# A change to a kernel

A Trainium2 kernel in Tile for eight cores. Each change is traced through the code before it is run; then its result is given, and at the end why.

## The inputs

From the reference program:

~~~python
kernel_name = 'mk_sandwich_d1_jaxref_r4_a0256f'
_drawn_inputs = setup_float32
def setup_float32(seed: int=0):
    np.random.seed(seed)
    _w = jnp.asarray
    def _L0_attn_setup():
        import jax, jax.numpy as jnp
        import numpy as np
        B, T, HID = (16, 128, 256)
        NH, NKV, D = (8, 4, 128)
        THETA = 10000.0
        def _rotate_half(x):
            x1, x2 = (x[..., :x.shape[-1] // 2], x[..., x.shape[-1] // 2:])
            return jnp.concatenate((-x2, x1), axis=-1)
        key = jax.random.key(0)
        k0, k1, k2, k3, k4 = jax.random.split(key, 5)
        s = 0.02
        return {'hidden_states': jax.random.normal(k0, (B, T, HID), dtype=jnp.float32), 'Wq': s * jax.random.normal(k1, (HID, NH * D), dtype=jnp.float32), 'Wk': s * jax.random.normal(k2, (HID, NKV * D), dtype=jnp.float32), 'Wv': s * jax.random.normal(k3, (HID, NKV * D), dtype=jnp.float32), 'Wo': s * jax.random.normal(k4, (NH * D, HID), dtype=jnp.float32)}
    _L0_attn_in = _L0_attn_setup()
    def _L0_ffn_setup():
        import jax, jax.numpy as jnp
        import numpy as np
        N_EXPERTS = 8
        TOP_K = 2
        D_MODEL = 256
        HIDDEN = 1024
        ROUTED_H = 256
        BATCH, SEQ = (2, 1024)
        key = jax.random.key(0)
        ks = jax.random.split(key, 8)
        std = 0.02
        return {'x': jax.random.normal(ks[0], (BATCH, SEQ, D_MODEL), dtype=jnp.float32), 'w12': std * jax.random.normal(ks[1], (N_EXPERTS, 2 * ROUTED_H, D_MODEL), dtype=jnp.float32), 'w3': std * jax.random.normal(ks[2], (N_EXPERTS, D_MODEL, ROUTED_H), dtype=jnp.float32), 'shared_w1': std * jax.random.normal(ks[3], (HIDDEN, D_MODEL), dtype=jnp.float32), 'shared_w2': std * jax.random.normal(ks[4], (HIDDEN, D_MODEL), dtype=jnp.float32), 'shared_w3': std * jax.random.normal(ks[5], (D_MODEL, HIDDEN), dtype=jnp.float32), 'router_w': std * jax.random.normal(ks[6], (N_EXPERTS, D_MODEL), dtype=jnp.float32), 'expert_bias': jnp.zeros((N_EXPERTS,), dtype=jnp.float32)}
    _L0_ffn_in = _L0_ffn_setup()
    _d = {'L0_attn_hidden_states': _L0_attn_in['hidden_states'], 'L0_attn_Wq': _L0_attn_in['Wq'], 'L0_attn_Wk': _L0_attn_in['Wk'], 'L0_attn_Wv': _L0_attn_in['Wv'], 'L0_attn_Wo': _L0_attn_in['Wo'], 'L0_ffn_w12': _L0_ffn_in['w12'], 'L0_ffn_w3': _L0_ffn_in['w3'], 'L0_ffn_shared_w1': _L0_ffn_in['shared_w1'], 'L0_ffn_shared_w2': _L0_ffn_in['shared_w2'], 'L0_ffn_shared_w3': _L0_ffn_in['shared_w3'], 'L0_ffn_router_w': _L0_ffn_in['router_w'], 'L0_ffn_expert_bias': _L0_ffn_in['expert_bias']}
    _x0 = _d['L0_attn_hidden_states']
    _d['L0_attn_hidden_states'] = jax.random.normal(jax.random.fold_in(jax.random.key(0), 1), (16, 512, 256), dtype=_x0.dtype)
    del _x0
    return _d
def setup_float32(seed=0):
    import zlib
    import numpy as np
    out = dict(_drawn_inputs(seed))
    spreads = {'L0_ffn_expert_bias': (0.0, 0.1)}
    factors = {}
    for name, (base, spread) in spreads.items():
        noise = np.random.default_rng([zlib.crc32(name.encode()), seed]).standard_normal(out[name].shape)
        drawn = base * np.exp(spread * noise) if base else spread * noise
        out[name] = jnp.asarray(drawn.astype(out[name].dtype))
    for name, factor in factors.items():
        out[name] = (out[name] * factor).astype(out[name].dtype)
    return out
def setup_inputs():
    return {k: jnp.asarray(v).astype(jnp.bfloat16) for k, v in setup_float32(0).items()}
~~~

## The kernel

This version passes the check below.

~~~python
from contextlib import ExitStack
import numpy as np
import ml_dtypes
import concourse.bass as bass
from concourse import mybir
from concourse.libnrt import PhysicalAddress, logical_to_physical_core_id
from concourse.replica_groups import get_dma_mask_from_physical
BF = mybir.dt.bfloat16
F = mybir.dt.float32
I32 = mybir.dt.int32
U32 = mybir.dt.uint32
ALU = mybir.AluOpType
ACT = mybir.ActivationFunctionType
ET = mybir.EngineType
AX = mybir.AxisListType
EPS = 1e-5
NH, NKV, T, HID, E = 8, 4, 512, 256, 8
SCALE = 1.0 / float(np.sqrt(128.0))
NT = 15
BAD_AT = 8191.5
def input_shard_spec():
    return {"L0_attn_hidden_states": (("core_a", "core_b", "hbm"), None, None)}
def bf16(a):
    return np.ascontiguousarray(a).astype(ml_dtypes.bfloat16)
def rope_tables():
    d = np.arange(64, dtype=np.float64) * 2.0 / 128.0
    inv = 1.0 / 10000.0**d
    ang = np.outer(inv, np.arange(T, dtype=np.float64))
    cos, sin = np.cos(ang), np.sin(ang)
    return np.stack([bf16(np.concatenate([cos, cos], 0)), bf16(np.concatenate([-sin, sin], 0))], 1)
def small_consts():
    return np.concatenate([bf16(np.eye(128)), bf16(np.triu(np.ones((128, 128)), 1)), bf16(np.ones((128, 128)))], 1)
def route_consts():
    row = np.concatenate([np.arange(8.0), np.arange(4) * 128.0, np.tril(np.ones((8, 8)), -1).ravel(), np.arange(15.0), [0.0]])
    return np.tile(row.astype(np.float32), (128, 1))
def kernel(tc, ins, outs):
    nc = tc.nc
    x = ins["L0_attn_hidden_states"][:, :, :].flatten_outer_dims()
    out = outs[0][:, :, :].flatten_outer_dims()
    cs_d = nc.inline_tensor(rope_tables(), name="ropecs")
    c_d = nc.inline_tensor(small_consts(), name="smallc")
    rc_d = nc.inline_tensor(route_consts(), name="routec")
    XS = [nc.dram_tensor(f"xslots{b}", [NT * 128, 256], BF) for b in range(2)]
    YS = [nc.dram_tensor(f"yslots{b}", [NT * 128, 256], BF) for b in range(2)]
    rx = nc.dram_tensor("rx", [7, 8, 128, 256], BF)
    es = ExitStack()
    with es:
        W = es.enter_context(tc.sbuf_pool(name="w", bufs=1))
        A = es.enter_context(tc.sbuf_pool(name="act", bufs=1))
        P = es.enter_context(tc.psum_pool(name="ps", bufs=1))
        att = ExitStack()
        Q = att.enter_context(tc.sbuf_pool(name="att", bufs=2))
        M = es.enter_context(tc.sbuf_pool(name="tmp", bufs=2, side="right"))
        def big(dt=F, n=1024):
            return P.tile([128, n], dt, name="big", tag="big", bufs=2)
        def sm(dt=F, n=512):
            return P.tile([128, n], dt, name="sm", tag="sm", bufs=4)
        es.enter_context(tc.manual_schedule(engines={ET.SP, ET.PE, ET.Pool, ET.DVE, ET.Activation}))
        xs = A.tile([128, 8, 256], BF, name="xs")
        xv = x.rearrange("(n p) d -> p n d", p=128)
        cst = W.tile([128, 384], BF, name="cst")
        wq = W.tile([128, 2, 1024], BF, name="wq")
        wk = W.tile([128, 2, 512], BF, name="wk")
        wv = W.tile([128, 2, 512], BF, name="wv")
        cs = W.tile([128, 2, T], BF, name="cs")
        wo = W.tile([128, 8, 256], BF, name="wo")
        rw = W.tile([8, 256], BF, name="rw")
        rc = W.tile([128, 92], F, name="rc")
        biasb = W.tile([128, 8], BF, name="biasb")
        nc.sync.dma_start(out=xs[:, 0:2, :], in_=xv[:, 0:2, :])
        nc.scalar.dma_start(out=xs[:, 2:4, :], in_=xv[:, 2:4, :])
        nc.sync.dma_start(out=wk[:], in_=ins["L0_attn_Wk"][:, :].rearrange("(k p) n -> p k n", p=128))
        nc.scalar.dma_start(out=cst[:], in_=c_d[:, :])
        nc.sync.dma_start(out=wq[:, :, 0:512], in_=ins["L0_attn_Wq"][:, 0:512].rearrange("(k p) n -> p k n", p=128))
        nc.sync.dma_start(out=wv[:], in_=ins["L0_attn_Wv"][:, :].rearrange("(k p) n -> p k n", p=128))
        nc.sync.dma_start(out=cs[:], in_=cs_d[:, :, :])
        nc.sync.dma_start(out=xs[:, 4:8, :], in_=xv[:, 4:8, :])
        nc.sync.dma_start(out=wq[:, :, 512:1024], in_=ins["L0_attn_Wq"][:, 512:1024].rearrange("(k p) n -> p k n", p=128))
        nc.sync.dma_start(out=rw[:], in_=ins["L0_ffn_router_w"][:, :])
        ident, upper, ones = cst[:, 0:128], cst[:, 128:256], cst[:, 256:384]
        cosT, sinT = cs[:, 0, :], cs[:, 1, :]
        w1T = W.tile([128, 2, 1024], BF, name="w1T")
        w2T = W.tile([128, 2, 1024], BF, name="w2T")
        w3T = W.tile([128, 8, 256], BF, name="w3T")
        rT = W.tile([128, 2, 16], BF, name="rT")
        weT = W.tile([128, 8, 1536], BF, name="weT")
        neghalf = W.tile([128, 8], F, name="neghalf")
        epst = W.tile([128, 8], F, name="epst")
        zero = W.tile([128, 256], BF, name="zero")
        warm = W.tile([128, 1], F, name="warm")
        nc.vector.memset(zero[:], 0.0)
        nc.vector.memset(epst[:], EPS)
        nc.vector.memset(neghalf[:], -0.5)
        nc.scalar.activation(out=warm[:], in_=epst[:, 0:1], func=ACT.Sqrt)
        pw = sm()
        for _ in range(18):
            nc.tensor.matmul(pw[:, 0:256], lhsT=zero[:, 0:128], rhs=zero[:], start=True, stop=True)
        vsb = Q.tile([128, 8, 4, 130], BF, name="vsb", bufs=1)
        nc.gpsimd.memset(vsb[:, :, :, 128:129], 1.0)
        def load_early():
            nc.sync.dma_start(out=wo[:], in_=ins["L0_attn_Wo"][:, :].rearrange("(k p) n -> p k n", p=128))
            nc.sync.dma_start_transpose(out=w1T[:], in_=ins["L0_ffn_shared_w1"][:, :])
            nc.sync.dma_start_transpose(out=w2T[:], in_=ins["L0_ffn_shared_w2"][:, :])
        def load_late():
            nc.sync.dma_start(out=rc[:], in_=rc_d[:, :])
            nc.sync.dma_start(out=biasb[:], in_=ins["L0_ffn_expert_bias"][:].rearrange("(o e) -> o e", o=1).broadcast_to([128, 8]))
            for b in range(2):
                nc.sync.dma_start(out=XS[b][:, :].rearrange("(n p) d -> p n d", p=128), in_=zero[:, None, :].broadcast_to([128, NT, 256]))
            nc.sync.dma_start_transpose(out=w3T[:], in_=ins["L0_ffn_shared_w3"][:, :])
            for e in range(8):
                nc.sync.dma_start_transpose(out=weT[:, e, 0:1024].rearrange("p (k h) -> p k h", k=2), in_=ins["L0_ffn_w12"][e, :, :])
                nc.sync.dma_start_transpose(out=weT[:, e, 1024:1536].rearrange("p (k h) -> p k h", k=2), in_=ins["L0_ffn_w3"][e, :, :])
        def rstd_of(var_ap, n, tag):
            ve = M.tile([128, n], F, name="ve", tag=f"ve{n}", bufs=4)
            nc.gpsimd.tensor_tensor(out=ve[:], in0=var_ap, in1=epst[:, 0:n], op=ALU.add)
            r = A.tile([128, n], F, name="rs" + tag)
            nc.gpsimd.tensor_tensor(out=r[:], in0=ve[:], in1=neghalf[:, 0:n], op=ALU.pow)
            return r
        def stats(src, mv_out):
            st = M.tile([128, 6], F, name="st", bufs=4)
            nc.vector.bn_stats(out=st[:], in_=src)
            nc.vector.bn_aggr(out=mv_out, in_=st[:])
        xT = A.tile([128, 2, 1024], BF, name="xT")
        qk = Q.tile([128, 2, 12, T], BF, name="qk", bufs=1)
        def ln_in(b):
            mv = A.tile([128, 4, 2], F, name=f"mv1_{b}")
            xh = Q.tile([128, 4, 256], BF, name="xh")
            rs = M.tile([128, 4], F, name="rs1")
            for n in range(4):
                stats(xs[:, 4 * b + n, :], mv[:, n, :])
                yield
            nc.scalar.activation(out=rs[:], in_=mv[:, :, 1], func=ACT.Sqrt, bias=epst[:, 0:1])
            nc.vector.reciprocal(out=rs[:], in_=rs[:])
            yield
            for hh in range(2):
                pt = sm(BF, 1024)
                for n in (2 * hh, 2 * hh + 1):
                    nc.vector.tensor_scalar(out=xh[:, n, :], in0=xs[:, 4 * b + n, :], scalar1=mv[:, n, 0:1], scalar2=rs[:, n : n + 1], op0=ALU.subtract, op1=ALU.mult)
                    for k in range(2):
                        o = k * 256 + (n - 2 * hh) * 128
                        nc.tensor.transpose(pt[:, o : o + 128], xh[:, n, k * 128 : (k + 1) * 128], ident)
                c0 = b * 512 + hh * 256
                nc.scalar.copy(out=xT[:, :, c0 : c0 + 256], in_=pt[:, 0:512].rearrange("p (k t) -> p k t", k=2))
                yield
        turning = []
        def turn_step():
            if turning:
                turning.pop(0)()
        def qk_chunk(b, c, pool_t2):
            p = big()
            for i in range(2):
                h = 2 * c + i
                for k in range(2):
                    wsrc = wq[:, k, h * 128 : (h + 1) * 128] if h < 8 else wk[:, k, (h - 8) * 128 : (h - 7) * 128]
                    nc.tensor.matmul(p[:, i * 512 : (i + 1) * 512], lhsT=wsrc, rhs=xT[:, k, b * 512 : (b + 1) * 512], start=(k == 0), stop=(k == 1))
            sl = slice(2 * c, 2 * c + 2)
            raw = Q.tile([128, 2, T], BF, name="raw", bufs=4)
            swp = Q.tile([128, 2, T], BF, name="swp", bufs=4)
            nc.scalar.copy(out=raw[:], in_=p[:].rearrange("p (i t) -> p i t", i=2))
            nc.sync.dma_start(out=swp[0:64], in_=raw[64:128])
            nc.sync.dma_start(out=swp[64:128], in_=raw[0:64])
            cb = cosT[:, None, :].broadcast_to([128, 2, T])
            sb = sinT[:, None, :].broadcast_to([128, 2, T])
            t1 = Q.tile([128, 2, T], BF, name="t1", bufs=4)
            t2 = Q.tile([128, 2, T], BF, name="t2", bufs=3)
            nc.vector.tensor_tensor(out=t1[:], in0=raw[:], in1=cb, op=ALU.mult)
            def second():
                eng = nc.gpsimd if pool_t2 else nc.vector
                eng.tensor_tensor(out=t2[:], in0=swp[:], in1=sb, op=ALU.mult)
            def both():
                nc.vector.tensor_tensor(out=qk[:, b, sl, :], in0=t1[:], in1=t2[:], op=ALU.add)
            def rest():
                second()
                both()
            if pool_t2:
                turning.extend([second, both])
            else:
                turning.append(rest)
        def v_tile(b, n):
            p = sm()
            for k in range(2):
                nc.tensor.matmul(p[:], lhsT=xT[:, k, (4 * b + n) * 128 : (4 * b + n + 1) * 128], rhs=wv[:, k, :], start=(k == 0), stop=(k == 1))
            nc.scalar.copy(out=vsb[:, 4 * b + n, :, 0:128], in_=p[:].rearrange("p (g d) -> p g d", g=4))
        def qkv(b):
            for ci, c in enumerate([4, 0, 1, 5, 2, 3]):
                qk_chunk(b, c, ci in (2, 4))
                yield
                if ci in (1, 2):
                    for n in (2 * ci - 2, 2 * ci - 1):
                        v_tile(b, n)
                        yield
        osb = A.tile([128, 2, 4, 8, 128], BF, name="osb")
        rl = A.tile([128, 2, 32], F, name="rl")
        rlv = rl[:].rearrange("p b (i h) -> p b i h", i=4)
        PARTS = ([(0, 512)], [(1, 384)], [(2, 256), (3, 128)])
        def attn(b):
            def score(g, widths, ptiles):
                p = big()
                tot = sum(w for _, w in widths)
                pt = Q.tile([128, 2, tot], BF, name=f"pt{widths[0][0]}", bufs=3)
                for i in range(2):
                    off = 0
                    for j, w in widths:
                        nc.tensor.matmul(p[:, i * 512 + off : i * 512 + off + w], lhsT=qk[:, b, 8 + g, j * 128 : (j + 1) * 128], rhs=qk[:, b, 2 * g + i, j * 128 : 512], start=True, stop=True)
                        off += w
                nc.scalar.activation(out=pt[:], in_=p[:].rearrange("p (i t) -> p i t", i=2)[:, :, 0:tot], func=ACT.Exp, scale=SCALE)
                off = 0
                for j, w in widths:
                    nc.gpsimd.affine_select(out=pt[:, :, off : off + 128], in_=pt[:, :, off : off + 128], pattern=[[0, 2], [1, 128]], compare_op=ALU.is_ge, fill=0.0, base=0, channel_multiplier=-1)
                    ptiles.append((pt, off))
                    off += w
            def weighted(g, i, ptiles):
                po = sm()
                for h in range(2):
                    for j in range(i + 1):
                        pt, off = ptiles[j]
                        s = off + (i - j) * 128
                        nc.tensor.matmul(po[:, h * 129 : (h + 1) * 129], lhsT=pt[:, h, s : s + 128], rhs=vsb[:, 4 * b + j, g, 0:129], start=(j == 0), stop=(j == i))
                pov = po[:, 0:258].rearrange("p (h d) -> p h d", h=2)
                r2 = rlv[:, b, i, 2 * g : 2 * g + 2]
                nc.vector.reciprocal(out=r2, in_=pov[:, :, 128])
                nc.vector.tensor_tensor(out=osb[:, b, i, 2 * g : 2 * g + 2, :], in0=pov[:, :, 0:128], in1=r2[:, :, None].broadcast_to([128, 2, 128]), op=ALU.mult)
            prev = []
            for w in PARTS:
                score(0, w, prev)
                yield
            for g in range(4):
                cur = []
                for w, rows in zip(PARTS, ((0, 1), (2,), (3,))):
                    if g < 3:
                        score(g + 1, w, cur)
                    for i in rows:
                        weighted(g, i, prev)
                    yield
                prev = cur
        def range_flag():
            ok = A.tile([128, 64], F, name="ok")
            okb = A.tile([128, 64], BF, name="okb")
            flat = rl[:].rearrange("p b n -> p (b n)")
            nc.vector.tensor_scalar(out=ok[:], in0=flat, scalar1=1e-20, scalar2=None, op0=ALU.is_ge)
            nc.vector.scalar_tensor_tensor(out=okb[:], in0=flat, scalar=1e30, in1=ok[:], op0=ALU.is_le, op1=ALU.mult)
            yield
            pf = sm()
            nc.tensor.matmul(pf[0:1, 0:64], lhsT=ones[:, 0:1], rhs=okb[:], start=True, stop=True)
            cnt = A.tile([1, 1], F, name="okc")
            nc.vector.tensor_reduce(out=cnt[:], in_=pf[0:1, 0:64], axis=AX.X, op=ALU.add)
            bad = flag["bad"] = A.tile([1, 1], I32, name="bad")
            nc.vector.tensor_scalar(out=bad[:], in0=cnt[:], scalar1=BAD_AT, scalar2=None, op0=ALU.is_lt)
            yield
        flag = {}
        def attn_true_max(b, bad):
            rv = nc.values_load(bad[0:1, 0:1], engines=[ET.PE, ET.Activation, ET.DVE, ET.Pool], min_val=0, max_val=1)
            with tc.If(rv > 0):
                for h in range(8):
                    g = h // 2
                    for i in range(4):
                        n = (i + 1) * 128
                        p = sm()
                        nc.tensor.matmul(p[:, 0:n], lhsT=qk[:, b, h, i * 128 : n], rhs=qk[:, b, 8 + g, 0:n], start=True, stop=True)
                        s = Q.tile([128, 512], F, name="fs", tag="t1")
                        nc.scalar.copy(out=s[:, 0:n], in_=p[:, 0:n])
                        nc.gpsimd.affine_select(out=s[:, i * 128 : n], in_=s[:, i * 128 : n], pattern=[[-1, 128]], compare_op=ALU.is_ge, fill=-3.0e38, base=0, channel_multiplier=1)
                        m = M.tile([128, 1], F, name="fm")
                        nc.vector.tensor_reduce(out=m[:], in_=s[:, 0:n], axis=AX.X, op=ALU.max)
                        nc.vector.tensor_scalar(out=s[:, 0:n], in0=s[:, 0:n], scalar1=m[:], scalar2=None, op0=ALU.subtract)
                        pe = Q.tile([128, 512], BF, name="fp", tag="t2")
                        nc.scalar.activation(out=pe[:, 0:n], in_=s[:, 0:n], func=ACT.Exp, scale=SCALE)
                        tp = sm(BF, 1024)
                        for j in range(i + 1):
                            nc.tensor.transpose(tp[:, j * 128 : (j + 1) * 128], pe[:, j * 128 : (j + 1) * 128], ident)
                        ts = Q.tile([128, 512], BF, name="ft", tag="raw", bufs=4)
                        nc.vector.tensor_copy(out=ts[:, 0:n], in_=tp[:, 0:n])
                        po = sm()
                        for j in range(i + 1):
                            nc.tensor.matmul(po[:, 0:129], lhsT=ts[:, j * 128 : (j + 1) * 128], rhs=vsb[:, 4 * b + j, g, 0:129], start=(j == 0), stop=(j == i))
                        rr = M.tile([128, 1], F, name="fr")
                        nc.vector.reciprocal(out=rr[:], in_=po[:, 128:129])
                        nc.vector.tensor_scalar(out=osb[:, b, i, h, :], in0=po[:, 0:128], scalar1=rr[:], scalar2=None, op0=ALU.mult)
        x1 = A.tile([128, 8, 256], F, name="x1")
        nca = A.tile([128, 8], F, name="nca")
        xh2 = A.tile([128, 8, 256], BF, name="xh2")
        x2T = A.tile([128, 2, 1024], BF, name="x2T")
        def post(b):
            mva = A.tile([128, 4, 2], F, name=f"mva{b}")
            mvb = A.tile([128, 4, 2], F, name=f"mvb{b}")
            oTs, pas, rsa = {}, {}, {}
            def turn(i):
                pt = sm(BF, 1024)
                for h in range(8):
                    nc.tensor.transpose(pt[:, h * 128 : (h + 1) * 128], osb[:, b, i, h, :], ident)
                oTs[i] = M.tile([128, 8, 128], BF, name="oT")
                nc.scalar.copy(out=oTs[i][:], in_=pt[:].rearrange("p (h t) -> p h t", h=8))
            rsb = {}
            def project(i):
                n = 4 * b + i
                pa = pas[i] = sm()
                for h in range(8):
                    nc.tensor.matmul(pa[:, 0:256], lhsT=oTs[i][:, h, :], rhs=wo[:, h, :], start=(h == 0), stop=(h == 7))
                stats(pa[:, 0:256], mva[:, i, :])
                rsa[i] = rstd_of(mva[:, i, 1:2], 1, f"a{n}")
            def residual(i):
                n = 4 * b + i
                nc.vector.scalar_tensor_tensor(out=x1[:, n, :], in0=pas[i][:, 0:256], scalar=rsa[i][:], in1=xs[:, n, :], op0=ALU.mult, op1=ALU.add)
                stats(x1[:, n, :], mvb[:, i, :])
                rsb[i] = rstd_of(mvb[:, i, 1:2], 1, f"b{n}")
                nc.vector.scalar_tensor_tensor(out=nca[:, n : n + 1], in0=mva[:, i, 0:1], scalar=-1.0, in1=rsa[i][:], op0=ALU.mult, op1=ALU.mult)
            def normal(i):
                n = 4 * b + i
                nc.vector.tensor_scalar(out=xh2[:, n, :], in0=x1[:, n, :], scalar1=mvb[:, i, 0:1], scalar2=rsb[i][:], op0=ALU.subtract, op1=ALU.mult)
            def flip(i):
                n = 4 * b + i
                pt = sm(BF, 1024)
                for k in range(2):
                    nc.tensor.transpose(pt[:, k * 128 : (k + 1) * 128], xh2[:, n, k * 128 : (k + 1) * 128], ident)
                nc.scalar.copy(out=x2T[:, :, n * 128 : (n + 1) * 128], in_=pt[:, 0:256].rearrange("p (k t) -> p k t", k=2))
            fs = {"T": turn, "A": project, "B": residual, "C": normal, "F": flip}
            for slot in "T0 T1 A0 T2 A1 B0 T3 A2 B1 C0 A3 B2 C1 F0 B3 C2 F1 C3 F2 F3".split():
                fs[slot[0]](int(slot[1]))
                yield slot
        gate = A.tile([128, 8, 2], F, name="gate")
        idx = A.tile([128, 8, 2], I32, name="idx")
        eis = {}
        def route(b):
            pr = sm()
            for i in range(4):
                for k in range(2):
                    nc.tensor.matmul(pr[:, i * 8 : (i + 1) * 8], lhsT=x2T[:, k, (4 * b + i) * 128 : (4 * b + i + 1) * 128], rhs=rT[:, k, 0:8], start=(k == 0), stop=(k == 1))
            sc = M.tile([128, 4, 8], F, name="sc")
            nc.scalar.activation(out=sc[:], in_=pr[:, 0:32].rearrange("p (i e) -> p i e", i=4), func=ACT.Tanh, scale=0.5)
            yield
            nc.vector.tensor_scalar(out=sc[:], in0=sc[:], scalar1=0.5, scalar2=0.5, op0=ALU.mult, op1=ALU.add)
            sel = M.tile([128, 4, 8], F, name="sel")
            nc.vector.tensor_tensor(out=sel[:], in0=sc[:], in1=biasb[:, None, :].broadcast_to([128, 4, 8]), op=ALU.add)
            m8 = M.tile([128, 4, 8], F, name="m8")
            mi = M.tile([128, 4, 8], U32, name="mi")
            for i in range(4):
                nc.vector.max(out=m8[:, i, :], in_=sel[:, i, :])
            for i in range(4):
                nc.vector.max_index(out=mi[:, i, :], in_max=m8[:, i, :], in_values=sel[:, i, :])
            yield
            mf = M.tile([128, 4, 2], F, name="mf")
            nc.vector.tensor_copy(out=mf[:], in_=mi[:, :, 0:2])
            oh = M.tile([128, 4, 2, 8], F, name="oh")
            nc.vector.tensor_tensor(out=oh[:], in0=mf[:, :, :, None].broadcast_to([128, 4, 2, 8]), in1=rc[:, None, None, 0:8].broadcast_to([128, 4, 2, 8]), op=ALU.is_equal)
            ohs = M.tile([128, 4, 8], BF, name="ohs")
            nc.vector.tensor_tensor(out=ohs[:], in0=oh[:, :, 0, :], in1=oh[:, :, 1, :], op=ALU.add)
            yield
            pc = sm()
            for i in range(4):
                nc.tensor.matmul(pc[:, 32:40], lhsT=ones, rhs=ohs[:, i, :], start=(i == 0), stop=(i == 3))
            for i in range(4):
                nc.tensor.matmul(pc[:, i * 8 : i * 8 + 8], lhsT=upper, rhs=ohs[:, i, :], start=True, stop=(i == 0))
                for q in range(i):
                    nc.tensor.matmul(pc[:, i * 8 : i * 8 + 8], lhsT=ones, rhs=ohs[:, q, :], start=False, stop=(q == i - 1))
            gt = M.tile([128, 8, 4], F, name="gt")
            nc.vector.tensor_tensor(out=gt[:], in0=pc[:, 32:40, None].broadcast_to([128, 8, 4]), in1=rc[:, None, 8:12].broadcast_to([128, 8, 4]), op=ALU.is_gt)
            nt = M.tile([128, 8], F, name="nt")
            nc.vector.tensor_reduce(out=nt[:], in_=gt[:], axis=AX.X, op=ALU.add)
            yield
            cm = M.tile([128, 8, 8], F, name="cm")
            nc.vector.tensor_tensor(out=cm[:], in0=nt[:, None, :].broadcast_to([128, 8, 8]), in1=rc[:, 12:76].rearrange("p (a b) -> p a b", a=8), op=ALU.mult)
            first = M.tile([128, 8], F, name="first")
            nc.vector.tensor_reduce(out=first[:], in_=cm[:], axis=AX.X, op=ALU.add)
            pm = M.tile([128, 4, 8], F, name="pm")
            nc.vector.scalar_tensor_tensor(out=pm[:], in0=first[:, None, :].broadcast_to([128, 4, 8]), scalar=128.0, in1=pc[:, 0:32].rearrange("p (i e) -> p i e", i=4), op0=ALU.mult, op1=ALU.add)
            yield
            pp = M.tile([128, 4, 2, 8], F, name="pp")
            nc.vector.tensor_tensor(out=pp[:], in0=oh[:], in1=pm[:, :, None, :].broadcast_to([128, 4, 2, 8]), op=ALU.mult)
            pf = M.tile([128, 4, 2], F, name="pf")
            nc.vector.tensor_reduce(out=pf[:], in_=pp[:], axis=AX.X, op=ALU.add)
            nc.vector.tensor_copy(out=idx[:, 4 * b : 4 * b + 4, :], in_=pf[:])
            yield
            sc_ins = []
            for i in range(4):
                for k in range(2):
                    n = 4 * b + i
                    d = nc.gpsimd.indirect_dma_start(out=XS[b][:, :], out_offset=bass.IndirectOffsetOnAxis(ap=idx[:, n, k : k + 1], axis=0), in_=xh2[:, n, :], in_offset=None)
                    for q in sc_ins:
                        tc.declare_no_dep(d.ins, q, reason="every (token, choice) has a slot of its own")
                    sc_ins.append(d.ins)
                    yield
            last = M.tile([1, 8], F, name="last")
            nc.vector.tensor_tensor(out=last[:], in0=first[0:1, :], in1=nt[0:1, :], op=ALU.add)
            le = M.tile([1, 15, 8], F, name="le")
            nc.vector.tensor_tensor(out=le[:], in0=rc[0:1, 76:91, None].broadcast_to([1, 15, 8]), in1=last[:, None, :].broadcast_to([1, 15, 8]), op=ALU.is_ge)
            ef = M.tile([1, 16], F, name="ef")
            nc.vector.tensor_reduce(out=ef[:, 0:15], in_=le[:], axis=AX.X, op=ALU.add)
            ei = A.tile([1, 16], I32, name=f"ei{b}")
            nc.vector.tensor_scalar(out=ei[:, 0:15], in0=ef[:, 0:15], scalar1=7.0, scalar2=None, op0=ALU.min)
            eis[b] = ei
            yield
            tg = M.tile([128, 4, 2, 8], F, name="tg")
            nc.vector.tensor_tensor(out=tg[:], in0=oh[:], in1=sc[:, :, None, :].broadcast_to([128, 4, 2, 8]), op=ALU.mult)
            nc.vector.tensor_reduce(out=gate[:, 4 * b : 4 * b + 4, :], in_=tg[:], axis=AX.X, op=ALU.add)
            yield
        osend = A.tile([128, 8, 256], BF, name="osend")
        hs_of = {}
        def shared_h(b):
            ts = slice(b * 512, (b + 1) * 512)
            hs = hs_of[b] = C.tile([128, 8, 512], BF, name="hs", bufs=2)
            for j in range(8):
                p = big()
                for half in range(2):
                    for k in range(2):
                        wsrc = (w1T if half == 0 else w2T)[:, k, j * 128 : (j + 1) * 128]
                        nc.tensor.matmul(p[:, half * 512 : (half + 1) * 512], lhsT=wsrc, rhs=x2T[:, k, ts], start=(k == 0), stop=(k == 1))
                s = M.tile([128, 512], BF, name="silu", bufs=3)
                nc.scalar.activation(out=s[:], in_=p[:, 0:512], func=ACT.Silu)
                nc.vector.tensor_tensor(out=hs[:, j, :], in0=s[:], in1=p[:, 512:1024], op=ALU.mult)
                yield
        def shared_y(b, i):
            py = sm()
            for j in range(8):
                nc.tensor.matmul(py[:, 0:256], lhsT=hs_of[b][:, j, i * 128 : (i + 1) * 128], rhs=w3T[:, j, :], start=(j == 0), stop=False)
            return py
        def sparse_load(b):
            xg = C.tile([128, 2, NT * 128], BF, name=f"xg{b}", bufs=1)
            for a, z in ((0, 4), (4, 8), (8, 12), (12, 15)):
                nc.sync.dma_start_transpose(out=xg[:, :, a * 128 : z * 128], in_=XS[b][a * 128 : z * 128, :])
            return xg
        def sparse(b, xg):
            ev = {}
            def load_ids(u):
                if u < len(pairs):
                    t0, w = pairs[u]
                    _, vals = nc.values_load_multi_w_load_instructions(eis[b][0:1, t0 : t0 + w], engines=[ET.PE], min_val=0, max_val=7, skip_runtime_bounds_check_because="a count of experts clamped to 7")
                    ev.update({t0 + q: v for q, v in enumerate(vals)})
            pairs = [(t, min(2, NT - t)) for t in range(0, NT, 2)]
            hps, hTs = {}, {}
            def up(u):
                t0, w = pairs[u]
                p = big()
                for q in range(w):
                    t = t0 + q
                    for k in range(2):
                        nc.tensor.matmul(p[:, q * 512 : (q + 1) * 512], lhsT=xg[:, k, t * 128 : (t + 1) * 128], rhs=weT[:, bass.ds(ev[t], 1), k * 512 : (k + 1) * 512].rearrange("p o m -> p (o m)"), start=(k == 0), stop=(k == 1))
                pv = p[:].rearrange("p (q m) -> p q m", q=2)
                s = M.tile([128, 2, 256], BF, name="silu", bufs=3)
                nc.scalar.activation(out=s[:, 0:w, :], in_=pv[:, 0:w, 0:256], func=ACT.Silu)
                hps[u] = C.tile([128, 2, 256], BF, name="hp", bufs=3)
                nc.vector.tensor_tensor(out=hps[u][:, 0:w, :], in0=s[:, 0:w, :], in1=pv[:, 0:w, 256:512], op=ALU.mult)
            def flip(u):
                w = pairs[u][1]
                pt = sm(BF, 1024)
                for q in range(w):
                    for k in range(2):
                        nc.tensor.transpose(pt[:, (2 * q + k) * 128 : (2 * q + k + 1) * 128], hps[u][:, q, k * 128 : (k + 1) * 128], ident)
                hTs[u] = C.tile([128, 4, 128], BF, name="hT", bufs=3)
                nc.vector.tensor_copy(out=hTs[u][:, 0 : 2 * w, :], in_=pt[:, 0 : 256 * w].rearrange("p (a t) -> p a t", t=128))
            def down(u):
                t0, w = pairs[u]
                py = sm()
                for q in range(w):
                    for k in range(2):
                        nc.tensor.matmul(py[:, q * 256 : (q + 1) * 256], lhsT=hTs[u][:, 2 * q + k, :], rhs=weT[:, bass.ds(ev[t0 + q], 1), 1024 + k * 256 : 1024 + (k + 1) * 256].rearrange("p o m -> p (o m)"), start=(k == 0), stop=(k == 1))
                ys = C.tile([128, 2, 256], BF, name="ys", bufs=3)
                nc.scalar.copy(out=ys[:, 0:w, :], in_=py[:, 0 : 256 * w].rearrange("p (q d) -> p q d", d=256))
                nc.sync.dma_start(out=YS[b][t0 * 128 : (t0 + w) * 128, :].rearrange("(q p) d -> p q d", p=128), in_=ys[:, 0:w, :])
            load_ids(0)
            load_ids(1)
            yield
            for u in range(len(pairs) + 3):
                load_ids(u + 2)
                if u < len(pairs):
                    up(u)
                if 0 <= u - 2 < len(pairs):
                    flip(u - 2)
                if 0 <= u - 3 < len(pairs):
                    down(u - 3)
                yield
        def gather(b, i):
            yg = C.tile([128, 2, 256], BF, name="yg", bufs=4)
            for k in range(2):
                n = 4 * b + i
                nc.gpsimd.indirect_dma_start(out=yg[:, k, :], out_offset=None, in_=YS[b][:, :], in_offset=bass.IndirectOffsetOnAxis(ap=idx[:, n, k : k + 1], axis=0))
            return yg
        mvy = A.tile([128, 8, 2], F, name="mvy")
        rsy = {}
        def gate_diag(n):
            dg = C.tile([128, 2, 128], BF, name="dg", bufs=4)
            for k in range(2):
                nc.vector.tensor_scalar(out=dg[:, k, :], in0=ident, scalar1=gate[:, n, k : k + 1], scalar2=None, op0=ALU.mult)
            return dg
        def add_routed(n, py, dg, yg, tail):
            for k in range(2):
                nc.tensor.matmul(py[:, 0:256], lhsT=dg[:, k, :], rhs=yg[:, k, :], start=False, stop=(k == 1))
            stats(py[:, 0:256], mvy[:, n, :])
            if tail:
                rsy[n] = A.tile([128, 1], F, name=f"rsy{n}")
                nc.scalar.activation(out=rsy[n][:], in_=mvy[:, n, 1:2], func=ACT.Sqrt, bias=epst[:, 0:1])
                nc.vector.reciprocal(out=rsy[n][:], in_=rsy[n][:])
            else:
                rsy[n] = rstd_of(mvy[:, n, 1:2], 1, f"y{n}")
        def finish(n, py):
            acc = C.tile([128, 256], F, name="acc")
            cb = M.tile([128, 1], F, name="cb")
            nc.vector.scalar_tensor_tensor(out=acc[:], in0=py[:, 0:256], scalar=rsy[n][:], in1=x1[:, n, :], op0=ALU.mult, op1=ALU.add)
            nc.vector.scalar_tensor_tensor(out=cb[:], in0=mvy[:, n, 0:1], scalar=rsy[n][:], in1=nca[:, n : n + 1], op0=ALU.mult, op1=ALU.subtract, reverse1=True)
            nc.scalar.activation(out=osend[:, n, :], in_=acc[:], func=ACT.Identity, bias=cb[:])
        def step(gen, count=1):
            for _ in range(count):
                next(gen, None)
        def drain(gen):
            for _ in gen:
                pass
        drain(ln_in(0))
        q0, q1, l1 = qkv(0), qkv(1), ln_in(1)
        step(q0, 3)
        for _ in range(5):
            step(q0)
            step(l1)
            turn_step()
        step(q0)
        drain(l1)
        turn_step()
        drain(q0)
        turn_step()
        prt = sm(BF, 1024)
        for k in range(2):
            nc.tensor.transpose(prt[:, k * 16 : k * 16 + 8], rw[:, k * 128 : (k + 1) * 128], ident[0:8, 0:8])
        nc.vector.tensor_copy(out=rT[:, :, 0:8], in_=prt[:, 0:32].rearrange("p (k e) -> p k e", k=2)[:, :, 0:8])
        load_early()
        a0 = attn(0)
        for t in range(15):
            if t % 3 < 2:
                step(q1)
            step(a0)
            turn_step()
        while turning:
            turn_step()
        load_late()
        a1, p0, r0 = attn(1), post(0), route(0)
        step(a1, 3)
        for t in range(12):
            step(p0, 2)
            step(a1)
            if t >= 10:
                step(r0)
        drain(p0)
        step(r0)
        drain(a1)
        step(r0)
        att.close()
        C = es.enter_context(tc.sbuf_pool(name="moe", bufs=2))
        h0, p1, r1, f = shared_h(0), post(1), route(1), range_flag()
        plan = "p r h p r p h p f p p s h p p f s h p p p p s s h p p p p s h p p p s s h p p s h p s r r h"
        for what in plan.split():
            step({"p": p1, "r": r0, "s": r0, "h": h0, "f": f}[what])
        drain(p1)
        drain(r0)
        drain(h0)
        xg0 = sparse_load(0)
        s0 = sparse(0, xg0)
        step(s0)
        for _ in range(6):
            step(r1)
            step(s0)
        drain(s0)
        drain(r1)
        xg1 = sparse_load(1)
        yg0 = [gather(0, i) for i in range(4)]
        h1 = shared_h(1)
        s1 = sparse(1, xg1)
        step(s1)
        step(h1, 4)
        step(s1, 3)
        pys = {}
        for i in range(4):
            dg = gate_diag(i)
            pys[i] = shared_y(0, i)
            add_routed(i, pys[i], dg, yg0[i], False)
            step(s1)
            finish(i, pys[i])
        drain(s1)
        def own_store(a, z):
            nc.sync.dma_start(out=out[a * 128 : z * 128, :].rearrange("(n p) d -> p n d", p=128), in_=osend[:, a:z, :])
        own_store(0, 4)
        rxp = rx[:, :, :, :].rearrange("r n p d -> r p n d")
        od = out.rearrange("(r n p) d -> r n p d", p=128, n=8)
        pieces = [(0, 4), (4, 6), (6, 8)]
        with tc.collective(replica_groups=[list(range(8))], shared_outs=[rx[:, :, :, :]], shared_ins=[xg1[:]], sems=len(pieces)) as cc:
            def ship(which):
                for arm in tc.SwitchCoreId([ET.Pool, ET.SP]):
                    rank = arm.logical % 8
                    base = arm.logical - rank
                    def phys(r):
                        return PhysicalAddress.from_phys(logical_to_physical_core_id(base + r, arm.node_id_4), node_id=arm.node_id_4)
                    if not rank and 0 in which:
                        cc.wait_entry_barrier(synchronizes=[])
                    for pi in which:
                        a, z = pieces[pi]
                        if rank:
                            dst = phys(0)
                            cc.remote_dma(
                                rxp[rank - 1, :, a:z, :],
                                osend[:, a:z, :],
                                remote_sem=cc.sems[pi],
                                pid=dst.pnc,
                                routing_id=dst.rid,
                                dma_engine_mask=get_dma_mask_from_physical(arm.pa.phys, dst.phys),
                            )
                        else:
                            tot = sum(bin(get_dma_mask_from_physical(phys(r).phys, arm.pa.phys)).count("1") for r in range(1, 8))
                            cc.wait_inc(cc.sems[pi], tot, acquire=[rx[:, a:z, :, :]])
                            if pi == 0:
                                for r in range(1, 8):
                                    nc.sync.dma_start(out=od[r, a:z, :, :], in_=rx[r - 1, a:z, :, :])
                            else:
                                nc.sync.dma_start(out=od[1:8, a:z, :, :], in_=rx[:, a:z, :, :])
            ship([0])
            yg1 = [gather(1, i) for i in range(4)]
            drain(h1)
            for i in range(4):
                pys[i] = shared_y(1, i)
            dgs = [gate_diag(4 + i) for i in range(4)]
            for i in range(4):
                add_routed(4 + i, pys[i], dgs[i], yg1[i], True)
                if i:
                    finish(3 + i, pys[i - 1])
                if i == 2:
                    own_store(4, 6)
            finish(7, pys[3])
            own_store(6, 8)
            ship([1, 2])
~~~

## The check

Each version is built for the chip and then run in the instruction-level simulator with its race detector on. The run must end, and the outputs must be finite and agree with the reference within bounds. A version can fail by a data race, a semaphore race, a deadlock, NaN or inf, wrong values, a read of memory that it has not written, or a refusal by the build. The simulator fills memory that was never written with NaN and refuses most reads of bytes that still belong to an earlier tile. Tile gives a tile its slot at its first write; tiles of one tag take their slots in the order in which the code first writes them, while other ready work may be reordered; a deadlock over slots is found when the kernel is built.

## Change 1, to the kernel above

~~~diff
--- before.py
+++ after.py
@@ -154,28 +154,27 @@
                     wsrc = wq[:, k, h * 128 : (h + 1) * 128] if h < 8 else wk[:, k, (h - 8) * 128 : (h - 7) * 128]
                     nc.tensor.matmul(p[:, i * 512 : (i + 1) * 512], lhsT=wsrc, rhs=xT[:, k, b * 512 : (b + 1) * 512], start=(k == 0), stop=(k == 1))
             sl = slice(2 * c, 2 * c + 2)
-            raw = Q.tile([128, 2, T], BF, name="raw", bufs=4)
-            swp = Q.tile([128, 2, T], BF, name="swp", bufs=4)
+            raw = Q.tile([128, 2, T], BF, name="raw", bufs=3)
+            swp = Q.tile([128, 2, T], BF, name="swp", bufs=7)
             nc.scalar.copy(out=raw[:], in_=p[:].rearrange("p (i t) -> p i t", i=2))
             nc.sync.dma_start(out=swp[0:64], in_=raw[64:128])
             nc.sync.dma_start(out=swp[64:128], in_=raw[0:64])
             cb = cosT[:, None, :].broadcast_to([128, 2, T])
             sb = sinT[:, None, :].broadcast_to([128, 2, T])
-            t1 = Q.tile([128, 2, T], BF, name="t1", bufs=4)
             t2 = Q.tile([128, 2, T], BF, name="t2", bufs=3)
-            nc.vector.tensor_tensor(out=t1[:], in0=raw[:], in1=cb, op=ALU.mult)
+            nc.vector.tensor_tensor(out=qk[:, b, sl, :], in0=raw[:], in1=cb, op=ALU.mult)
             def second():
                 eng = nc.gpsimd if pool_t2 else nc.vector
                 eng.tensor_tensor(out=t2[:], in0=swp[:], in1=sb, op=ALU.mult)
             def both():
-                nc.vector.tensor_tensor(out=qk[:, b, sl, :], in0=t1[:], in1=t2[:], op=ALU.add)
+                nc.vector.tensor_tensor(out=qk[:, b, sl, :], in0=qk[:, b, sl, :], in1=t2[:], op=ALU.add)
             def rest():
                 second()
                 both()
-            if pool_t2:
-                turning.extend([second, both])
-            else:
-                turning.append(rest)
+            def pooled():
+                second()
+                turning.insert(1, both)
+            turning.append(pooled if pool_t2 else rest)
         def v_tile(b, n):
             p = sm()
             for k in range(2):
@@ -183,7 +182,7 @@
             nc.scalar.copy(out=vsb[:, 4 * b + n, :, 0:128], in_=p[:].rearrange("p (g d) -> p g d", g=4))
         def qkv(b):
             for ci, c in enumerate([4, 0, 1, 5, 2, 3]):
-                qk_chunk(b, c, ci in (2, 4))
+                qk_chunk(b, c, ci in (1, 3, 5))
                 yield
                 if ci in (1, 2):
                     for n in (2 * ci - 2, 2 * ci - 1):
@@ -505,16 +504,19 @@
                 pass
         drain(ln_in(0))
         q0, q1, l1 = qkv(0), qkv(1), ln_in(1)
-        step(q0, 3)
-        for _ in range(5):
-            step(q0)
-            step(l1)
-            turn_step()
+        step(q0)
+        step(l1, 5)
+        step(q0, 5)
+        turn_step()
+        step(q0)
+        turn_step()
         step(q0)
         drain(l1)
         turn_step()
-        drain(q0)
-        turn_step()
+        step(q0, 2)
+        for _ in range(10):
+            turn_step()
+            step(q1)
         prt = sm(BF, 1024)
         for k in range(2):
             nc.tensor.transpose(prt[:, k * 16 : k * 16 + 8], rw[:, k * 128 : (k + 1) * 128], ident[0:8, 0:8])
@@ -522,10 +524,8 @@
         load_early()
         a0 = attn(0)
         for t in range(15):
-            if t % 3 < 2:
-                step(q1)
+            turn_step()
             step(a0)
-            turn_step()
         while turning:
             turn_step()
         load_late()
~~~

### Trace

1. The diff, hunk by hunk.
 - `raw`: 4 to 3 slots. `swp`: 4 to 7 slots. Tag `t1` is gone from `qk_chunk`; the cosine product goes straight into `qk[:, b, sl, :]`, and `both` adds `t2` into it in place.
 - `pooled` replaces the pair `[second, both]`: it runs `second`, then `turning.insert(1, both)`.
 - `qkv`: Pool takes the sine product for ci 1, 3, 5 instead of 2, 4.
 - The prologue: `l1` is stepped earlier, and all of `q1` is emitted before `prt`, `load_early` and `attn(0)`.
 - The `attn(0)` loop: only `turn_step` and `step(a0)` remain.

2. Counts of generator steps. `qkv` yields for ci 0 (1), ci 1 (3), ci 2 (3), ci 3, 4, 5 (1 each), so 10. `q0` is stepped 1+5+1+1+2 = 10. `q1` is stepped 10 times in the new loop. No code follows the last yield, so no chunk or V tile is lost. `ln_in(1)` yields 4 + 1 + 2 = 7; `step(l1, 5)` covers the statistics and the reciprocal, and `drain(l1)` does the two transposed halves before the first `step(q1)`. So `xT[:, :, 512:1024]` is written ahead of every read by batch 1.

3. Is every `both` emitted ahead of the score that reads its slice? Now that the cosine product sits in `qk`, a late add would give finite wrong scores. Number the chunks 0 to 5 for batch 0 (c = 4, 0, 1, 5, 2, 3) and 6 to 11 for batch 1; r is `rest`, P `pooled`, b a deferred `both`.
 - After `step(q0)` and `step(q0, 5)`: [r0, P1, r2]. `turn_step` runs r0. After v3, P1 is popped first, leaving [r2], and insert at 1 gives [r2, b1].
 - Chunk 3 is added: [r2, b1, P3]. After `drain(l1)`, r2 runs. Chunks 4 and 5: [b1, P3, r4, P5].
 - Trip 1 of the ten: b1; chunk 6. Trip 2: P3 gives [r4, b3, P5, r6]; chunk 7. Trip 3: r4. Trip 4: b3. Trip 5: P5 gives [r6, b5, P7]; chunk 8. Trip 6: r6. Trip 7: b5.
 - Batch 0 is therefore complete in the trace at trip 7, three trips before `attn(0)` starts.

4. The rest for batch 1. Trip 8: P7 gives [r8, b7], then chunk 9. Trip 9: r8, then chunk 10. Trip 10: b7, then chunk 11, leaving [P9, r10, P11]. In the `attn(0)` loop, t = 0 runs P9 giving [r10, b9, P11]; t = 1 r10; t = 2 b9; t = 3 P11, where the list is empty and insert at 1 simply appends; t = 4 b11. Batch 1 ends there, and `attn(1)` is created and stepped only after the 15 trips. The `while turning` loop finds nothing. Meanwhile `attn(0)` reads `qk[:, 0]` only. The order question closes.

5. Slots of `swp`, 7. Chunk n's two DMAs need `second` of chunk n-7. Chunk 7 (trip 2) needs 0, run long before; chunk 11 (trip 10) needs 4, run in trip 3. At most a few are outstanding at once, for example 9, 10, 11 at the end. No DMA on SP waits for an instruction emitted later.

6. Slots of `raw`, 3. Chunk n's scalar copy needs chunk n-3's readers: the two DMAs and the cosine multiply, all emitted inside that chunk's own call. The multiply waits only for `raw` and `cs`, never for a swap. DVE may stand at a `rest` waiting for a swap DMA, but that swap waits only for an earlier ACT copy and its free slot. Chunk 3 needs chunk 0, chunk 11 needs chunk 8, with r7 or b7 ahead on DVE needing nothing later. No cycle.

7. Slots of `t2`, 3, given at first write. The writes run 0, 1, 2, ... 11 in the traced order, matching the chunks. `second` n needs `both` n-3: `second` 3 (trip 2) needs b0; 4 (trip 3) needs b1 from trip 1; 5 (trip 5) needs b2; 6 (trip 6) needs b3 from trip 4; 8 (trip 9) needs b5 from trip 7; 11 (t = 3) needs b8 from trip 9. All are earlier.

8. Can Pool and the others form a ring in attention? Pool runs P9, then the first `affine_select`, and so on. P9 waits for chunk 9's swaps, which wait for an ACT copy and PE matmuls emitted before any score. DVE's b9 waits for Pool's P9, earlier. PE's weighted matmuls wait for selects. Each edge points back in the trace, so no ring.

9. Is the in-place add legal and right? `out` and `in0` are the same access pattern, so each element is read and replaced at one address. The Trainium skill warns of partial overlap in the two-port modes, and states that `tensor_tensor` has no such mode. The cosine product was bf16 in `t1` and is bf16 in `qk`, so rounding is unchanged. The skill also says a same-engine read after write on VectorE needs a semaphore; here both instructions name overlapping bytes of `qk`, so the dependence is tracked and the wait is generated.

10. Pool's multiply reads SBUF operands only, `swp` and `sinT`, and writes `t2`. More of them changes speed, not legality.

11. Loads. `xs[:, 4:8, :]`, the second half of `wq`, and `rw` are issued in the opening block, ahead of all moved readers. `load_early` now follows all swaps on SP; `wo` is first read in `post`. All DMA transposes stay on SP.

12. Space: a [128, 2, 512] bf16 tile is 2,048 bytes a partition. `t1` frees 4, `raw` frees 1, `swp` adds 3: net 4 KiB less. `attn_true_max` names tag `t1`, but nothing calls it.

13. PSUM: `big` tiles are emptied by the copy in the same call, V tiles likewise; `prt` takes an `sm` slot whose earlier users are all consumed. Eight banks as before.

14. Weighing: no fault survives. The riskiest new access is the add into `qk` after the cosine write, with scores reading the same bytes. For batch 0 it closes with b5 in trip 7 of `for _ in range(10)`, and for batch 1 with b11 at t = 4. The forecast is a pass.

Verdict before the run: it passes the check (chance of passing: 92 in 100).

### Result

The version passed the check.

## Why change 1 passed

A near version deadlocked:

~~~text
concourse.bass_interp.DeadlockException: Deadlock detected!
Tile t1_367 (needed by I-369, InstTensorTensor from kernel.py::166) is waiting for a slot of tag 't1' (without tag= or offset=, a tile's tag is its name) of pool 'att' (bufs=4); all of that tag's slots are held by t1_295, t1_326, t1_339, t1_353.
Tile swp_388 (needed by I-390, InstDMACopy from kernel.py::160) is waiting for a slot of tag 'swp' (without tag= or offset=, a tile's tag is its name) of pool 'att' (bufs=4); all of that tag's slots are held by swp_322, swp_335, swp_349, swp_363.
[cut]
~~~

From that version to this one:

~~~diff
--- before.py
+++ after.py
@@ -155,6 +155,6 @@
                     nc.tensor.matmul(p[:, i * 512 : (i + 1) * 512], lhsT=wsrc, rhs=xT[:, k, b * 512 : (b + 1) * 512], start=(k == 0), stop=(k == 1))
             sl = slice(2 * c, 2 * c + 2)
-            raw = Q.tile([128, 2, T], BF, name="raw", bufs=4)
-            swp = Q.tile([128, 2, T], BF, name="swp", bufs=4)
+            raw = Q.tile([128, 2, T], BF, name="raw", bufs=3)
+            swp = Q.tile([128, 2, T], BF, name="swp", bufs=7)
             nc.scalar.copy(out=raw[:], in_=p[:].rearrange("p (i t) -> p i t", i=2))
             nc.sync.dma_start(out=swp[0:64], in_=raw[64:128])
@@ -162,12 +162,11 @@
             cb = cosT[:, None, :].broadcast_to([128, 2, T])
             sb = sinT[:, None, :].broadcast_to([128, 2, T])
-            t1 = Q.tile([128, 2, T], BF, name="t1", bufs=4)
             t2 = Q.tile([128, 2, T], BF, name="t2", bufs=3)
-            nc.vector.tensor_tensor(out=t1[:], in0=raw[:], in1=cb, op=ALU.mult)
+            nc.vector.tensor_tensor(out=qk[:, b, sl, :], in0=raw[:], in1=cb, op=ALU.mult)
             def second():
                 eng = nc.gpsimd if pool_t2 else nc.vector
                 eng.tensor_tensor(out=t2[:], in0=swp[:], in1=sb, op=ALU.mult)
             def both():
-                nc.vector.tensor_tensor(out=qk[:, b, sl, :], in0=t1[:], in1=t2[:], op=ALU.add)
+                nc.vector.tensor_tensor(out=qk[:, b, sl, :], in0=qk[:, b, sl, :], in1=t2[:], op=ALU.add)
             def rest():
                 second()
~~~

The easiest place to break was the order of cosine products against later adds on VectorE. The trace order emits chunk 7's product in trip 2 of `for _ in range(10)`, while chunk 3's `both` comes in trip 4.

In the near version each product took a slot of `t1` (bufs=4), held until its `both`. After chunk 6, chunks 3, 4, 5 and 6 had products without adds. Trip 2 runs only `second` for chunk 3, so chunk 7 found no slot, and the adds that would free one stood behind it on the same engine. The message shows `t1_367` waiting with four `t1` tiles held. In the replay, chunk 7's is the only product emitted while four earlier products still lack their adds, so these are chunk 7 and chunks 3 to 6.

The `swp_388` wait is likely a follow-on. Chunk 8 finds chunks 4 to 7 holding the slots, and `second` of chunk 4 is VectorE work emitted in trip 3, behind the stalled product. `second` of chunk 5 is Pool work, but its `t2` tile is first written after chunk 4's.

The line that prevents this is `nc.vector.tensor_tensor(out=qk[:, b, sl, :], in0=raw[:], in1=cb, op=ALU.mult)`: `qk` is one tile with room for every chunk, so only the first product claims its slot, which no other tile uses, and no later product claims any. The rule, from the message and the code: where `tc.manual_schedule` fixes an engine's order, a write needing a slot when all of its tag's slots are held must not precede, on its engine, the only work that can release one. The unchanged base kernel kept `t1` but emitted fewer products ahead of their adds.

On a chip. No chip run of this version is shown, and a pass in the simulator leaves that open.

The trace in hindsight. The forecast was right. Steps 6 and 7 decided it: the product waits only for `raw` and `cs`, and every `t2` slot is released by earlier work. Step 3's queue replay recounts correctly, with b3 in trip 4 and b5 in trip 7.

Step 6 is false in "r7 or b7": chunk 7 is pooled, so only b7 exists, and the VectorE work between chunks 8 and 11 includes r8 and b7.

Steps 5 to 7 assumed fixed rotation (n-7, n-3); the near version's message, that all of a tag's slots are held, reads as a wait for any free slot, though the tiles it lists fit either. Rotation is the stricter test here, so the findings stand. The most `swp` tiles awaiting `second` in emission order is four, at chunks 6 and 7.

The pass settles the build's slot order and the in-place add in the simulator.

To carry over. When a change emits more producers ahead of their consumers on one in-order engine, count the live tiles of each tag at every emission, and check whether any product claims a slot whose release is emitted later.
